# A change to a kernel

A Trainium2 kernel in raw Bass. Each change is traced through the code before it is run; then its result is given, and at the end why.

## The inputs

From the reference program:

~~~python
kernel_name = 'mk_seq_postln_d1_jaxref_r4_a902ff'
_drawn_inputs = setup_inputs
def setup_inputs(seed: int=0):
    np.random.seed(seed)
    _w = jnp.asarray
    def _L0_attn_setup():
        import jax, jax.numpy as jnp
        import numpy as np
        DIM = 256
        N_HEADS = 16
        HEAD_DIM = DIM // N_HEADS
        SCALE = HEAD_DIM ** (-0.5)
        key = jax.random.key(seed)
        k1, k2, k3 = jax.random.split(key, 3)
        x = jax.random.normal(k1, (4, 512, DIM), dtype=jnp.float32)
        w_qkv = jax.random.normal(k2, (DIM, 3 * DIM), dtype=jnp.float32) * DIM ** (-0.5)
        w_proj = jax.random.normal(k3, (DIM, DIM), dtype=jnp.float32) * DIM ** (-0.5)
        b_proj = jnp.zeros((DIM,), dtype=jnp.float32)
        return {'x': x, 'w_qkv': w_qkv, 'w_proj': w_proj, 'b_proj': b_proj}
    _L0_attn_in = _L0_attn_setup()
    def _L0_ffn_setup():
        import jax, jax.numpy as jnp
        import numpy as np
        B, C, D = (2, 512, 256)
        I = 512
        E, K = (8, 2)
        CF = 1.25
        key = jax.random.key(seed)
        k1, k2, k3, k4 = jax.random.split(key, 4)
        scale = 0.02
        return {'hidden_states': jax.random.normal(k1, (B, C, D), jnp.float32), 'Wg': jax.random.normal(k2, (E, D), jnp.float32) * scale, 'W1': jax.random.normal(k3, (E, D, 2 * I), jnp.float32) * scale, 'W2': jax.random.normal(k4, (E, I, D), jnp.float32) * scale}
    _L0_ffn_in = _L0_ffn_setup()
    _d = {'L0_attn_x': _L0_attn_in['x'], 'L0_attn_w_qkv': _L0_attn_in['w_qkv'], 'L0_attn_w_proj': _L0_attn_in['w_proj'], 'L0_attn_b_proj': _L0_attn_in['b_proj'], 'L0_ffn_Wg': _L0_ffn_in['Wg'], 'L0_ffn_W1': _L0_ffn_in['W1'], 'L0_ffn_W2': _L0_ffn_in['W2']}
    _x0 = _d['L0_attn_x']
    _d['L0_attn_x'] = jax.random.normal(jax.random.fold_in(jax.random.key(seed), 1), (32, 512, 256), dtype=_x0.dtype)
    del _x0
    return _d
def setup_inputs(seed=0):
    import zlib
    import numpy as np
    out = dict(_drawn_inputs(seed))
    spreads = {'L0_attn_b_proj': (0.0, 0.1)}
    factors = {'L0_ffn_Wg': 3.652, 'L0_ffn_W1': 3.188, 'L0_ffn_W2': 3.181}
    for name, (base, spread) in spreads.items():
        noise = np.random.default_rng([zlib.crc32(name.encode()), seed]).standard_normal(out[name].shape)
        drawn = base * np.exp(spread * noise) if base else spread * noise
        out[name] = jnp.asarray(drawn.astype(out[name].dtype))
    for name, factor in factors.items():
        out[name] = (out[name] * factor).astype(out[name].dtype)
    return out
~~~

## The kernel

This version passes the check below. Parts that the changes do not touch are left out, as marked.

~~~python
import math
from contextlib import ExitStack
import concourse.bass as bass
from concourse import mybir
P = 128
TILES = 4
SEQ = P * TILES
DIM = 256
KT = DIM // P
HEADS = 16
HD = DIM // HEADS
GROUPS = 4
HG = HEADS // GROUPS
GP = HG * HD
TERMS = 3
# ... lines 16 to 21 stand in the diff
ALL = GROUPS * UNITS
RING = 8
ROWS = 3
EXPERTS = 8
# ... lines 26 to 30 left out
ROW = DIM + 4
C_ID, C_DIFF, C_G1, C_E0 = DIM, DIM + 1, DIM + 2, DIM + 3
COL = 32
# ... lines 34 to 38 left out
ALU = mybir.AluOpType
ACT = mybir.ActivationFunctionType
AX = mybir.AxisListType
# ... lines 42 to 62 stand in the diff
        if isinstance(step_, int):
            STEPS.append(("pair", c_ // TILES, HG * (c_ % TILES) + step_))
# ... lines 65 to 75 stand in the diff
PIECES = [piece_ for n_ in NAMES for piece_ in pieces_of(n_)]
BY_DVE = [piece_ for piece_ in PIECES if piece_[0].rstrip("0123") in BY_DVE_KINDS]
BY_ACT = [piece_ for piece_ in PIECES if piece_ not in BY_DVE]
BANKS = 7
TURNS = []
for kind_, where_, which_ in STEPS:
    if kind_ == "pair":
        TURNS += [("rows", where_ * UNITS + which_), ("cols", where_ * UNITS + which_)]
    elif kind_ == "round":
        TURNS += [("round", piece_) for piece_ in pieces_of(which_)]
# ... lines 86 to 91 stand in the diff
    if not isinstance(value, int) or value > 0:
        engine.wait_ge(sem, value)
def settle(engine, sem):
    engine.sem_inc(sem, 1)
def wait_emptied(engine, s_free, by_and_value):
    by, value = by_and_value
    wait(engine, s_free[by], value)
class Iteration:
# ... lines 100 to 104 left out
        self.known = isinstance(pair, int)
        self.n_seq = n_seq
    def on(self, offset):
        return not self.known or 0 <= self.b + offset < self.n_seq
# ... lines 109 to 116 left out
    def full(self, name, shift=0):
        return self.counted(name, shift, NAMES, lambda name: OFFSET[name])
    def emptied(self, name, shift=0, piece=-1):
        last = pieces_of(name)[piece]
        by = int(last in BY_DVE)
        return by, self.counted(last, shift, BY_DVE if by else BY_ACT, lambda piece: OFFSET[piece[0]])
    def pairs(self, offset):
        return (self.pair + (self.odd + offset) // 2) * 16 + 16
    def last(self):
        return self.known and self.b == self.n_seq + 1
# ... lines 127 to 170 left out
class Plan:
    def __init__(self, sb, n_tokens, cap):
        self.per = cap // SEQ
        self.blank = EXPERTS * self.per
# ... lines 175 to 188 left out
    def column(self, n):
        n_half = self.halves_before(n)
        c = self.whole + n_half if self.is_half(n) else n - n_half
        return slice(c, c + 1)
    def rows(self, engine, n):
        last = 2 * self.blank + 1 if self.is_half(n) else self.blank
        return engine.value_load(self.numbers[0:1, 0, self.column(n)], min_val=0, max_val=last)
    def weights(self, engine, n):
        return engine.value_load(self.numbers[0:1, 1, self.column(n)], min_val=0, max_val=EXPERTS - 1)
    def tiles(self, n):
# ... lines 199 to 205 stand in the diff
    per = cap // SEQ
    assert cap % SEQ == 0 and per % 2 == 0 and per <= n_seq - 4 and (n_seq - 2) * SEQ >= cap
    x_rows = x.rearrange("b (p t) c -> b p (t c)", t=TILES)
    x1_rows = x1_dram.rearrange("(b p t) c -> b p t c", p=P, t=TILES)
    table_rows = table.rearrange("(n p t) c -> n p (t c)", p=P, t=TILES)
    with ExitStack() as ctx:
        def sb(name, shape, dt=F32):
            return ctx.enter_context(nc.sbuf_tensor(name, shape, dt))
        def psum(name, shape):
            return ctx.enter_context(nc.psum_tensor(name, shape, F32))
        def sem(name):
            return ctx.enter_context(nc.semaphore(name))
# ... lines 218 to 220 left out
        stacks = [sb(f"stack{i}", [P, PAIRS, SEQ], F32R) for i in range(2 * GROUPS)]
# ... lines 222 to 224 left out
        ident = sb("ident", [P, P])
        before = sb("before", [P, P], BF16)
# ... lines 227 to 238 left out
        blank = sb("blank", [P, TILES, ROW])
# ... lines 240 to 242 left out
        x_t = sb("x_t", [P, KT, SEQ])
        x_t_hi = sb("x_t_hi", [P, KT, SEQ], F32R)
        x_t_lo = sb("x_t_lo", [P, KT, SEQ], F32R)
        qk = [sb(f"qk{i}", [P, 2, SEQ]) for i in range(2)]
        v_part = sb("v_part", [P, SEQ])
        qk_hi = [sb(f"qk_hi{i}", [P, 4, SEQ], F32R) for i in range(2)]
        qk_lo = [sb(f"qk_lo{i}", [P, 4, SEQ], F32R) for i in range(2)]
        v = [sb(f"v{i}", [P, TILES, HEADS, HD + 1]) for i in range(2)]
        q_stack, k_stack = [[stacks[4 * (g // 2) + 2 * i + g % 2] for g in range(GROUPS)] for i in range(2)]
        peak = [sb(f"peak{i}", [P, UNITS]) for i in range(2)]
# ... lines 253 to 261 stand in the diff
        mv = sb("mv", [P, TILES, 2])
        var_eps = sb("var_eps", [P, TILES])
        rstd = sb("rstd", [P, TILES])
        row = [sb(f"row{i}", [P, TILES, ROW]) for i in range(2)]
        x1_t = sb("x1_t", [P, KT, SEQ])
        logit_t = sb("logit_t", [P, SEQ // 2])
        logit = sb("logit", [P, TILES, EXPERTS])
# ... lines 269 to 292 left out
        s_pad = sem("s_pad")
# ... lines 294 to 296 left out
        s_blank = sem("s_blank")
        s_gate = sem("s_gate")
        s_fill = sem("s_fill")
        s_x = [sem(f"s_x_{parity}") for parity in ("even", "odd")]
        s_xb = sem("s_xb")
        s_stack = [sem(f"s_stack{g}") for g in range(GROUPS)]
        s_aug = [sem(f"s_aug{g}") for g in range(GROUPS)]
# ... lines 304 to 307 left out
        s_cols = sem("s_cols")
        s_exp = sem("s_exp")
        s_pv = sem("s_pv")
        s_pvout = sem("s_pvout")
        s_full = sem("s_full")
        s_free = [sem("s_free_act"), sem("s_free_dve")]
# ... lines 314 to 320 stand in the diff
        s_y = sem("s_y")
        s_route = sem("s_route")
# ... lines 323 to 327 left out
        s_waited_sp, s_waited_pool = sem("s_waited_sp"), sem("s_waited_pool")
        s_waited_pe, s_waited_dve = sem("s_waited_pe"), sem("s_waited_dve")
        weights = Weights(stacks, w2_buf, xs_all, probs, w1, w2, [sem(f"s_raw1_{i}") for i in range(2)], sem("s_raw2"))
# ... lines 331 to 341 left out
        quarters = [flat(tensor, [SEQ // BLOCK, WIDTH]) for tensor in (qk[0], qk[1], blank)]
        meta_rows = [sb(f"meta_rows{i}", [P, TILES, ROW - DIM]) for i in range(RING_X)]
        turned = x_t
        x_hi = [x_t_hi[:], tokens_wide(w_qk_hi)]
        x_lo = [x_t_lo[:], tokens_wide(w_qk_lo)]
        raw1, raw2 = weights.raw1, weights.raw2
        w1_hi, w1_lo, w2_hi, w2_lo = weights.w1_hi, weights.w1_lo, weights.w2_hi, weights.w2_lo
# ... lines 349 to 355 stand in the diff
        s_chunk = [sem(f"s_chunk{i}") for i in range(RING_X)]
        s_early = sem("s_early")
# ... lines 358 to 387 left out
        def _(sp):
            sp.dma_start(xs[0].rearrange("p t c -> p (t c)"), x_rows[0]).then_inc(s_x[0], 16)
            sp.dma_start(w_in[:], w_qkv.rearrange("(k p) n -> p k n", p=P)).then_inc(s_w_in, 16)
            sp.dma_start(w_out[:], w_proj.rearrange("(k p) n -> p k n", p=P)).then_inc(s_weights, 16)
            sp.dma_start(gate_rows[:], w_gate).then_inc(s_weights, 16)
            sp.dma_start(bias[:], b_proj.rearrange("(a n) -> a n", a=1).to_broadcast([P, DIM])).then_inc(s_weights, 16)
            sp.dma_start(xs[1].rearrange("p t c -> p (t c)"), x_rows[1]).then_inc(s_x[1], 16)
            def load_rows(n):
                x_rows, meta = rows_of[plan.tiles(n)]
                rows = plan.rows(sp, n)
                for a in range(QUARTERS):
                    sp.dma_start(quarters[n % RING_X][a * BLOCK:(a + 1) * BLOCK, 0:cols(n) // BLOCK],
                                 x_rows[rows, a]).then_inc(s_chunk[n % RING_X], 16)
                sp.dma_start(meta_rows[n % RING_X][:, 0:plan.tiles(n)], meta[rows]).then_inc(s_chunk[n % RING_X], 16)
            def first_units():
                sp.wait_ge(s_early, 2)
                sp.wait_ge(s_scatter, SCATTERED * (n_seq - 2))
                sp.wait_ge(s_xb, n_seq)
                sp.wait_ge(s_lo, 4 * n_seq)
                sp.wait_ge(s_fill, FILLED)
                load_rows(0)
                weights.load_w1(sp, plan.weights(sp, 0), 0)
                sp.wait_ge(s_pv, n_seq * UNITS)
                weights.load_w1(sp, plan.weights(sp, 1), 1)
                load_rows(1)
                weights.load_w2(sp, plan.weights(sp, 0))
# ... lines 414 to 443 stand in the diff
                        for half_ in range(2):
# ... lines 445 to 469 stand in the diff
            for n in range(n_units):
                if n + 3 < n_units:
# ... lines 472 to 487 left out
        def _(pool):
            pool.memset(ident[:], 0.0).then_inc(s_const, 1)
# ... lines 490 to 530 left out
            def body(it):
                b = it.b
                def add_values(n):
                    if not it.on(1):
                        return
                    wait_emptied(pool, s_free, it.emptied(f"v{n}"))
# ... lines 537 to 539 left out
                def split_x():
                    for n in range(KT if it.on(1) and b >= 0 else 0):
                        wait_emptied(pool, s_free, it.emptied("xT"))
                        pool.tensor_copy(x_t_hi[:, n, :], x_t[:, n, :]).then_inc(s_xhi, 1)
# ... lines 544 to 546 left out
                def split_qk(n):
                    if not it.on(1) or b < 0:
                        return
                    par = (it.odd + 1) % 2
                    wait_emptied(pool, s_free, it.emptied(f"qk{n}"))
                    pool.tensor_tensor(qk[n % 2][:, 0], qk[n % 2][:, 0], qk[n % 2][:, 1], ALU.add).then_inc(s_qk, 1)
                    pool.wait_ge(s_qk, (b + 1) * 4 + (n + 1))
                    pool.tensor_copy(qk_hi[par][:, n, :], qk[n % 2][:, 0]).then_inc(s_hi, 1)
# ... lines 555 to 569 stand in the diff
                    if not it.on(-2):
                        return
                    pool.wait_ge(s_route, (b - 2) * ROUTE + HOT)
                    pool.tensor_tensor(both[:], hot[:, 0:TILES, :], hot[:, TILES:, :], ALU.add).then_inc(s_count, 1)
                    for t in range(1, TILES):
                        counted(t)
                        pool.tensor_tensor(count[:, t, :], count[:, t - 1, :], both[:, t - 1, :],
                                           ALU.add).then_inc(s_count, 1)
                    counted(COUNTED - 1)
                    pool.tensor_tensor(row_count[:], count[:, TILES - 1, :], both[:, TILES - 1, :],
                                       ALU.add).then_inc(s_count, 1)
                def find_slots():
                    if not it.on(-2):
                        return
                    wait_emptied(pool, s_free, it.emptied("place"))
                    for k in range(TOPK):
                        pool.tensor_tensor(hot_pos[:, k * TILES:(k + 1) * TILES, :], hot[:, k * TILES:(k + 1) * TILES, :],
                                           pos_all[:], ALU.mult).then_inc(s_count, 1)
                    if it.last():
                        pool.wait_ge(s_y, 16 * n_seq)
                        add_unit(0)
                    pool.wait_ge(s_route, (b - 1) * ROUTE)
                    pool.tensor_scalar(slot_f[:], chosen[:].rearrange("p k t -> p (k t)"), float(cap), None,
                                       ALU.mult).then_inc(s_count, 1)
                    counted(COUNTED + TOPK + 1)
                    pool.tensor_tensor(slot_f[:], slot_f[:], pos[:], ALU.add).then_inc(s_count, 1)
                    wait(pool, s_scatter, (b - 2) * (16 * TOPK * TILES))
                    counted(SLOTTED)
                    pool.tensor_tensor(slot_f[:], slot_f[:], over[:], ALU.add).then_inc(s_count, 1)
                    counted(SLOTTED + 1)
                    pool.tensor_copy(slot[:], slot_f[:]).then_inc(s_count, 1)
                    pool.tensor_tensor(row[it.odd][:, :, C_G1], e_lead[:], g0[:], ALU.mult).then_inc(s_count, 1)
                    pool.tensor_copy(row[it.odd][:, :, C_E0], chosen[:, 0, :])
                    pool.tensor_copy(row[it.odd][:].bitcast(U32)[:, :, C_ID], token[:])
                    counted(COUNT - 1)
                    pool.tensor_tensor(row[it.odd][:, :, C_DIFF], g0[:], row[it.odd][:, :, C_G1],
                                       ALU.subtract).then_inc(s_count, 1)
                    counted(COUNT)
                    pool.tensor_scalar(token[:], token[:], float(SEQ), None, ALU.add).then_inc(s_token, 1)
# ... lines 609 to 619 left out
                def deviation():
                    if it.on(-1):
                        pool.wait_ge(s_bn, 8 * b)
                        settle(pool, s_waited_pool)
# ... lines 624 to 626 left out
                def normal_rows():
                    if it.on(-1) and not (it.known and b == n_seq):
                        pool.wait_ge(s_pool, 2 * b)
                        wait(pool, s_scatter, (b - 2) * (16 * TOPK * TILES))
                        wait(pool, s_y, (b - 2) * 16)
                        settle(pool, s_waited_pool)
                        for t in range(TILES):
                            pool.tensor_scalar(row[1 - it.odd][:, t, 0:DIM], y[:, t, :], mv[:, t, 0:1], rstd[:, t:t + 1],
                                               ALU.subtract, ALU.mult).then_inc(s_x1, 1)
                def add_bias():
                    if it.on(1):
                        pool.wait_ge(s_x[1 - it.odd], it.pairs(1))
                        if it.on(-1):
                            wait_emptied(pool, s_free, it.emptied("proj1"))
                        pool.tensor_tensor(xb[(it.odd + 1) % 2][:], xs[1 - it.odd],
# ... lines 642 to 672 stand in the diff
            for n in range(1, n_units):
                add_unit(n)
            pool.wait_ge(s_add, added_before(n_units))
        @block.tensor
        def _(pe):
            pe.wait_ge(s_const, 8)
            def wait_bank(it, turn):
                kind, which, ago = it.before(turn)
                if kind == "rows":
                    wait(pe, s_max, (it.b - ago) * ALL + (which + 1))
                elif kind == "cols":
                    g, off = cols_of(which // UNITS)
                    wait(pe, s_exp, (it.b + (off - ago)) * ALL + (UNITS * g + which % UNITS + 1))
                elif kind == "round":
                    wait_emptied(pe, s_free, it.emptied(which[0], -ago, which[1]))
            def round_(it, name):
                b = it.b
                banks = [ps[it.bank(("round", piece))] for piece in pieces_of(name)]
                ps_m = banks[0]
# ... lines 692 to 695 left out
                def result_of(earlier, shift=0):
                    wait_emptied(pe, s_free, it.emptied(earlier, shift))
                def turn_halves(tiles):
                    for i, tile in enumerate(tiles):
                        for a, bank in enumerate(banks):
                            part = slice(a * HALF, (a + 1) * HALF)
                            last = pe.transpose(bank[0:tile.shape[1], i * HALF:(i + 1) * HALF], tile[part],
                                                ident[part, part])
                    return last
# ... lines 705 to 710 left out
                elif kind == "qk":
# ... lines 712 to 721 left out
                    for k in range(KT):
                        for p, (w, tok) in enumerate([(w_qk_hi, x_t_hi), (w_qk_hi, x_t_lo), (w_qk_lo, x_t_hi)]):
                            for a, bank in enumerate(banks):
                                part = slice(a * HALF, (a + 1) * HALF)
                                last = pe.matmul(bank[:], w[part, k, n, :], tok[part, k, :], start=k + p == 0,
                                                 stop=(k, p) == (KT - 1, 2))
                elif kind == "v":
# ... lines 729 to 732 left out
                    for t in range(2):
                        tok = slice((2 * n + t) * P, (2 * n + t + 1) * P)
                        for k in range(KT):
                            for p, (xt, w) in enumerate([(x_t_hi, w_v_hi), (x_t_hi, w_v_lo), (x_t_lo, w_v_hi)]):
                                for a, bank in enumerate(banks):
# ... lines 738 to 753 stand in the diff
                            last = pe.matmul(ps_m[:, t * DIM:(t + 1) * DIM], o_t[:, k, tok], w_out[:, k, :],
                                             start=k == 0, stop=k == KT - 1)
                elif kind == "x1T":
                    pe.wait_ge(s_x1, (b - 1) * TILES)
                    last = turn_halves([row[it.odd][:, t, k * P:(k + 1) * P] for k in range(KT) for t in range(TILES)])
                elif kind == "logit":
                    result_of("x1T")
                    for h in range(2):
                        for k in range(KT):
                            c = COL * (KT * h + k)
                            last = pe.matmul(ps_m[c:c + COL, 0:2 * P].rearrange("p (c q) -> p c q", c=2), gate_t[:, k, :],
                                             x1_t[:, k, :].rearrange("p (c h q) -> p h c q", c=2, h=2)[:, h],
                                             start=True, stop=True)
                elif kind == "logitT":
                    result_of("logit")
                    for c in range(2):
                        last = pe.transpose(ps_m[:, c * P:(c + 1) * P], logit_t[:, c * P:(c + 1) * P], ident[:])
                else:
                    pe.wait_ge(s_count, (b - 2) * COUNT + COUNTED)
                    pe.matmul(ps_m[:, 0:EXPERTS], before[:], row_count[:], start=True, stop=False)
                    last = pe.matmul(ps_m[:, 0:EXPERTS], ones[:], carry[:], start=False, stop=True)
# ... lines 775 to 778 left out
            def hidden(n, f):
                wait(pe, s_mul, n * FT + (f - 1))
                for part in range(2):
                    w_cols = slice(part * FF + f * P, part * FF + (f + 1) * P)
                    i = 0
                    for k in range(KT):
                        for w, xx in ((w1_hi, x_hi), (w1_lo, x_hi), (w1_hi, x_lo)):
                            last = pe.matmul(ps_hid[f % 2][:, part, 0:cols(n)], w[n % 2][k][:, w_cols],
                                             xx[n % 2][:, k, 0:cols(n)], start=i == 0, stop=i == 3 * KT - 1)
                            i += 1
                last.then_inc(s_hid, 1)
            def output(n):
                wait(pe, s_scaled, scaled_before(n))
                pe.wait_ge(s_w2, n + 1)
                pe.wait_ge(s_hlo, n * FT + FT)
                for t in range(plan.tiles(n)):
                    i = 0
                    for f in range(FT):
                        for hh, w in ((h_hi, w2_hi), (h_hi, w2_lo), (h_lo, w2_hi)):
                            last = pe.matmul(ps_out[:, t, :], hh[n % 2][:, f, t * P:(t + 1) * P], w[n % 2][:, f, :],
                                             start=i == 0, stop=i == 3 * FT - 1)
                            i += 1
                last.then_inc(s_out, 1)
            def ready(n):
                pe.wait_ge(s_w1, (n + 1) * KT)
                pe.wait_ge(s_tlo, n * KT + KT)
            def total():
# ... lines 806 to 812 stand in the diff
                hidden(0, 1)
                round_(it, "x1T")
                hidden(0, 2)
                round_(it, "logit")
# ... lines 817 to 884 left out
        def _(act):
# ... lines 886 to 930 left out
            def body(it):
                b = it.b
                def copy_out(out, in_):
                    act.copy(out, in_).then_inc(s_free[0], 1)
                def by_half(x_t, a):
                    return x_t[:].rearrange("p k (t a q) -> p a (k t) q", a=2, q=HALF)[:, a]
                def first_keys():
                    act.wait_ge(s_lo, 2)
                    act.wait_ge(s_pad, 2)
                    for half_ in range(2):
                        part = slice(half_ * (GP // 2), (half_ + 1) * (GP // 2))
                        for r, c in enumerate((qk_hi[0], qk_hi[0], qk_lo[0])):
                            rows = slice(HALF * half_ + HD * r, HALF * half_ + HD * (r + 1))
                            act.dma_start(k_stack[0][rows].bitcast(F32), c[part, 1, :].bitcast(F32)).then_inc(s_stack[0], 16)
                def empty(name):
                    banks = [ps[it.bank(("round", piece))] for piece in pieces_of(name)]
                    kind, n = name.rstrip("0123"), int(name[-1]) if name[-1].isdigit() else 0
                    if kind == "peak":
                        beta = b + OFFSET[name]
                        if n >= 2:
                            act.wait_ge(s_aug[n - 2], (beta + 1) * 32)
                        else:
                            wait(act, s_aug[n + 2], beta * 32)
                    elif kind == "xT":
                        wait(act, s_xlo, b * KT + KT)
                    elif kind == "v":
# ... lines 957 to 964 stand in the diff
                    if kind == "peak":
                        copy_out(peak_rows[n % 2][:], banks[0][0:2 * UNITS, 0:P])
                    elif kind == "qk":
                        for a in range(2):
                            copy_out(qk[n % 2][:, a], banks[a][:])
                    elif kind == "v":
                        copy_out(v[(it.odd + 1) % 2][:, 2 * n:2 * n + 2, :, 0:HD],
                                 banks[0][:].rearrange("p (t h d) -> p t h d", t=2, h=HEADS))
# ... lines 973 to 983 stand in the diff
                    if it.on(off):
                        if j % HG == 0:
                            wait(act, s_pv, (b + off) * 16 + (4 * g + j // HG - 1))
                        act.wait_ge(s_cols, (b + off) * 64 + (16 * g + j + 1))
# ... lines 988 to 999 stand in the diff
                    act.activation(e_lead[:], lead[:], ACT.Exp).then_inc(s_lead, 1)
                if it.last():
# ... lines 1002 to 1018 left out
                    leads()
                    return
# ... lines 1021 to 1027 stand in the diff
                            empty(which)
                    elif where % TILES == 0:
                        values_out(where // TILES)
# ... lines 1031 to 1036 left out
        def _(dve):
            dve.memset(gate_t[:], 0.0).then_inc(s_zero, 1)
            def split_weights(n):
# ... lines 1040 to 1043 left out
                def raws():
                    for g in range(2):
                        for k in range(KT):
                            first = QK_BLOCKS[n] * P + g * GP
# ... lines 1048 to 1072 left out
            C, H, W = plan.n_chunks, plan.n_halves, plan.whole - EARLY
# ... lines 1074 to 1288 left out
            def dve_constants():
# ... lines 1290 to 1294 left out
                for i in range(2):
                    dve.memset(v[i][:, :, :, HD:HD + 1], 1.0)
                dve.memset(ps_pv[:], 0.0)
                dve.memset(carry[:], 0.0)
                dve.memset(count[:, 0, :], 0.0).then_inc(s_zero, 1)
            def body(it):
# ... lines 1301 to 1310 stand in the diff
                    bank = it.bank(("round", (f"proj{n}", 0)))
                    tt = slice(2 * n, 2 * n + 2)
                    if n == 0:
                        wait(dve, s_x1, beta * TILES)
                    dve.tensor_tensor(y[:, tt, :], ps[bank][:].rearrange("p (t c) -> p t c", t=2),
                                      xb[(it.odd + 1) % 2][:, tt, :], ALU.add).then_inc(s_free[1], 1)
                def statistics(n):
                    wait_emptied(dve, s_free, it.emptied(f"proj{n}"))
                    for t in (2 * n, 2 * n + 1):
                        dve.bn_stats(stats[:, t, :], y[:, t, :]).then_inc(s_bn, 1)
                def aggregates(n):
                    dve.wait_ge(s_bn, (b - 1) * 8 + (4 * n + 2))
                    settle(dve, s_waited_dve)
# ... lines 1324 to 1392 left out
                        dve.tensor_reduce(peak[s % 2][:, u:u + 1], ps[it.bank(("rows", n))][:], AX.X, ALU.max,
                                          negate=True).then_inc(s_max, 1)
                def peaks(s, part):
                    g, off = (s - 1) % 4, 0 if s > 0 else -1
                    if it.on(off):
                        parts = peak_parts[g % 2][:].rearrange("p (a r u) -> p a r u", a=2, r=AUG)
                        heads = peak[g % 2][:].rearrange("p (a u) -> p a u", a=2)
                        if part == 0:
                            if (b + off, g) >= (0, 2):
                                dve.wait_ge(s_full, it.full(f"peak{(g - 2) % 4}", -1 if g in (0, 3) else 0))
                            dve.wait_ge(s_max, b * ALL + s * UNITS)
                            dve.tensor_copy(parts[:, :, 0], heads).then_inc(s_phi, 1)
                        else:
                            dve.wait_ge(s_phi, b * GROUPS + s)
                            dve.tensor_tensor(parts[:, :, 1], heads, parts[:, :, 0].bitcast(F32),
                                              ALU.subtract).then_inc(s_parts, 1)
# ... lines 1409 to 1470 left out
                for kind, where, which in STEPS:
                    if kind == "pair":
                        if (where, which) in route and it.on(-2):
                            route[where, which][0](*route[where, which][1:])
# ... lines 1475 to 1482 stand in the diff
                            if (where, which) == (2, 11):
                                turn_rows(0)
                            elif (where, which) in ((2, 14), (2, 15)):
                                low_w1(0, which - 14)
                            elif (where, which) == (3, 1):
                                low_x(0)
                    elif kind == "round" and it.on(OFFSET[which]):
# ... lines 1490 to 1497 left out
                if it.known and b == n_seq:
# ... lines 1499 to 1501 left out
                    for t in range(TILES):
                        dve.tensor_scalar(row[1 - it.odd][:, t, 0:DIM], y[:, t, :], mv[:, t, 0:1], rstd[:, t:t + 1],
                                          ALU.subtract, ALU.mult).then_inc(s_x1, 1)
# ... lines 1505 to 1518 left out
def final_norm(nc, y_dram, out_dram):
# ... lines 1520 to 1523 left out
    with ExitStack() as ctx:
        def sb(name, shape, dt=F32):
            return ctx.enter_context(nc.sbuf_tensor(name, shape, dt))
        def sem(name):
            return ctx.enter_context(nc.semaphore(name))
# ... lines 1529 to 1542 left out
        s_waited_sp, s_waited_act = sem("s_waited_sp_f"), sem("s_waited_act_f")
# ... lines 1544 to 1581 left out
        def _(dve):
            def statistics(i, r, q):
# ... lines 1584 to 1586 left out
                for t in range(TILES):
                    dve.wait_ge(s_bn, i * 8 + (t + 1))
                    settle(dve, s_waited_dve)
                    dve.bn_aggr(mv[r][:, t, :], stats[r][:, t, :]).then_inc(s_bn, 1)
            def normalise(i, r, q):
                dve.wait_ge(s_rstd, i + 1)
                wait(dve, s_store[r], q * 16)
                for t in range(TILES):
                    dve.tensor_scalar(z[r][:, t, :], y[r][:, t, :], mv[r][:, t, 0:1], rstd[r][:, t:t + 1],
                                      ALU.subtract, ALU.mult).then_inc(s_norm, 1)
            def body(i, r, q):
# ... lines 1598 to 1603 left out
                else:
                    normalise(i - 1, RING_Y - 1, q - 1)
            rings(dve, body)
            normalise(n_chunks - 1, RING_Y - 1, n_chunks // RING_Y - 1)
def transformer_layer(nc, x, w_qkv, w_proj, b_proj, w_gate, w1, w2, out):
    n_tokens = x.shape[0] * x.shape[1]
# ... lines 1610 to 1616 stand in the diff
    import concourse.bacc as _bacc
    import numpy as _np
    from concourse.bass_utils import run_bass_kernel_spmd as _run
# ... lines 1620 to 1630 left out
~~~

## The check

Each version is built for the chip and then run in the instruction-level simulator with its race detector on. The run must end, and the outputs must be finite and agree with the reference within bounds. A version can fail by a data race, a semaphore race, a deadlock, NaN or inf, wrong values, a read of memory that it has not written, or a refusal by the build. The simulator fills memory that was never written with NaN and refuses most reads of bytes that still belong to an earlier tile.

## Change 1, to the kernel above

~~~diff
--- before.py
+++ after.py
@@ -16,6 +16,7 @@
 STACK = TERMS * HD
 AUG = 2
 HALF = P // 2
+SLICES = 8
 PAIRS = HG // 2
 UNITS = HG * TILES
 QK_BLOCKS = (0, 2, 1, 3)
@@ -42,21 +43,23 @@
 ORDER = [
     [0, 1, 2, "pv", 3, "xT", "x1T"],
     [0, 1, "pv", 2, 3],
-    [0, "logit", "turn1", 1, 2, 3, "pv"],
+    [0, "logit", 1, 2, 3, "pv"],
     ["peak3", 0, 1, "qk0", 2, 3, "pv"],
     [0, 1, "qk1", 2, 3, "pv", "logitT"],
     [0, 1, 2, "pv", 3, "peak0"],
-    [0, 1, 2, "turn2", "pv", 3],
+    [0, 1, 2, "pv", 3],
     [0, "qk2", 1, 2, 3, "pv"],
     [0, 1, "qk3", 2, 3, "pv"],
     [0, 1, "v0", 2, 3, "pv"],
-    [0, 1, 2, "turn3", 3, "peak1", "pv"],
-    ["place", 0, 1, "oT", "pv", 2, 3],
+    [0, 1, 2, 3, "peak1", "pv"],
+    ["place", 0, 1, "pv", 2, 3],
     [0, "proj0", 1, 2, 3, "pv"],
     [0, 1, "proj1", 2, 3, "pv"],
-    [0, "turn0", 1, 2, 3, "pv"],
+    [0, 1, 2, 3, "pv"],
     ["peak2", 0, 1, "v1", 2, 3, "pv"],
 ]
+TURNED = (11, 42)
+LEADS = (2, 4)
 STEPS = []
 for c_, order_ in enumerate(ORDER):
     for step_ in order_:
@@ -65,11 +68,11 @@
         else:
             STEPS.append(("values" if step_ == "pv" else "round", c_, step_))
 NAMES = [step_[2] for step_ in STEPS if step_[0] == "round"]
-OFFSETS = {"xT": 1, "qk": 1, "v": 1, "turn": -1, "oT": -1, "proj": -1, "peak": 0,
+OFFSETS = {"xT": 1, "qk": 1, "v": 1, "proj": -1, "peak": 0,
            "x1T": -2, "logit": -2, "logitT": -2, "place": -2}
 OFFSET = {n: OFFSETS[n.rstrip("0123")] for n in NAMES}
-OFFSET["turn0"], OFFSET["peak3"] = 0, -1
-HALVED = ("xT", "x1T", "oT", "qk", "v")
+OFFSET["peak3"] = -1
+HALVED = ("xT", "x1T", "qk", "v")
 BY_DVE_KINDS = ("proj", "place", "logitT")
 def pieces_of(name):
     return [(name, i) for i in range(2 if name.rstrip("0123") in HALVED else 1)]
@@ -86,6 +89,8 @@
 PLACE = {turn: i for i, turn in enumerate(TURNS)}
 def cols_of(s):
     return (s + 2) % 4, -1 if s < 2 else 0
+def values_of(s):
+    return cols_of(s - 1) if s else (1, -1)
 def rows_unit(j):
     return 1 - j % 2, j // (2 * TILES), j % (2 * TILES) // 2
 def wait(engine, sem, value):
@@ -199,7 +204,7 @@
         return TILES // 2 if self.is_half(n) else TILES
     def tiles_before(self, n):
         return sum(self.tiles(i) for i in range(n))
-def attention_and_experts(nc, x, w_qkv, w_proj, b_proj, w_gate, w1, w2, x1_dram, table):
+def attention_and_experts(nc, x, w_qkv, w_proj, b_proj, w_gate, w1, w2, x1_dram, table, pv_dram, inv_dram):
     n_seq = x.shape[0]
     n_tokens = x1_dram.shape[0]
     cap = (table.shape[0] - SEQ) // EXPERTS
@@ -253,9 +258,9 @@
         peak_parts = [sb(f"peak_parts{i}", [P, 2 * UNITS], F32R) for i in range(2)]
         peak_rows = [sb(f"peak_rows{i}", [2 * UNITS, P]) for i in range(2)]
         pv = sb("pv", [P, SEQ])
-        pv_t = sb("pv_t", [P, SEQ])
-        rsum = sb("rsum", [P, UNITS])
-        o = sb("o", [P, TILES, DIM])
+        sums = [sb(f"sums{k}", [HALF, SEQ // SLICES]) for k in range(KT)]
+        inverse = [sb(f"inverse{k}", [HALF, SEQ // SLICES]) for k in range(KT)]
+        inverse_rows = sb("inverse_rows", [P, SEQ])
         o_t = sb("o_t", [P, KT, SEQ])
         y = sb("y", [P, TILES, DIM])
         stats = sb("stats", [P, TILES, 6])
@@ -314,7 +319,9 @@
         s_xhi, s_xlo = sem("s_xhi"), sem("s_xlo")
         s_hi, s_lo = sem("s_hi"), sem("s_lo")
         s_qk, s_v = sem("s_qk"), sem("s_v")
-        s_rsum, s_o = sem("s_rsum"), sem("s_o")
+        s_sums, s_pv_rows, s_o_rows = sem("s_sums"), sem("s_pv_rows"), sem("s_o_rows")
+        s_inverse, s_inverse_out, s_inverse_in = sem("s_inverse"), sem("s_inverse_out"), sem("s_inverse_in")
+        s_o = sem("s_o")
         s_bn = sem("s_bn")
         s_pool = sem("s_pool")
         s_x1 = sem("s_x1")
@@ -349,7 +356,7 @@
         hid, act_in = [[values[:].rearrange("p t h d -> p (t h d)")[:, i * SEQ:(i + 1) * SEQ] for i in range(2)]
                        for values in v]
         h_hi, h_lo = qk_hi, qk_lo
-        out = [o, y]
+        out = [o_t[:].rearrange("p k n -> p (k n)").rearrange("p (t c) -> p t c", c=DIM), y]
         gate = [sb(f"gate{i}", [P, TILES]) for i in range(2)]
         gate_part = sb("gate_part", [P, TILES])
         out_token = [sb(f"out_token{i}", [P, TILES], U32) for i in range(2)]
@@ -414,30 +421,62 @@
                 load_rows(2)
             def body(it):
                 b = it.b
-                if it.last():
-                    first_units()
-                for s in range(4):
+                def values_out(s):
+                    g, off = values_of(s)
+                    if it.on(off):
+                        n, k, a = (b + off) * GROUPS + g, g // 2, g % 2
+                        sp.wait_ge(s_pvout, n + 1)
+                        wait(sp, s_inverse, (b + off) * KT + (k - 1))
+                        sp.dma_start(sums[k][32 * a:32 * a + 32],
+                                     pv[HD:P:32].rearrange("h (j n) -> h j n", j=SLICES)).then_inc(s_sums, 16)
+                        wait(sp, s_o_rows, 16 * (n - 3))
+                        sp.dma_start(pv_dram[g], pv[:]).then_inc(s_pv_rows, 16)
+                def values_in(s):
+                    g, off = values_of(s)
+                    if it.on(off):
+                        n, k, a = (b + off) * GROUPS + g, g // 2, g % 2
+                        sp.wait_ge(s_pv_rows, 16 * (n + 1))
+                        if b + off > 0:
+                            sp.wait_ge(s_full, it.full("proj1", off))
+                        sp.dma_start(o_t[HALF * a:HALF * (a + 1), k],
+                                     pv_dram[g].rearrange("(h r) n -> h r n", r=32)[:, 0:HD]).then_inc(s_o_rows, 16)
+                def inverse_out(k):
+                    if it.on(-1):
+                        n = (b - 1) * KT + k
+                        sp.wait_ge(s_inverse, n + 1)
+                        wait(sp, s_inverse_in, 16 * n)
+                        sp.dma_start(inv_dram[k].rearrange("h (j n) -> (h j) n", j=SLICES),
+                                     inverse[k][:]).then_inc(s_inverse_out, 16)
+                def inverse_in(k):
+                    if it.on(-1):
+                        n = (b - 1) * KT + k
+                        sp.wait_ge(s_inverse_out, 16 * (n + 1))
+                        wait(sp, s_o, n)
+                        heads = inv_dram[k].rearrange("(h a) n -> h a n", a=1)
+                        sp.dma_start(inverse_rows[:], heads.to_broadcast([P // HD, HD, SEQ])).then_inc(s_inverse_in, 16)
+                def stacks(s, half_):
                     g, off = (s + 1) % 4, 0 if s < 3 else 1
                     if it.on(off):
-                        wait(sp, s_cols, (b + (off - 1)) * 64 + (UNITS * (g + 1)))
-                        settle(sp, s_waited_sp)
                         first_seq = it.known and b + off == 0
-                        sp.wait_ge(s_lo, 2 * (g // 2) + 2 if first_seq else (b + off) * 4 + 4)
-                        if first_seq:
-                            sp.wait_ge(s_pad, 2 * g + 2)
+                        if half_ == 0:
+                            wait(sp, s_cols, (b + (off - 1)) * 64 + (UNITS * (g + 1)))
+                            settle(sp, s_waited_sp)
+                            sp.wait_ge(s_lo, 2 * (g // 2) + 2 if first_seq else (b + off) * 4 + 4)
+                            if first_seq:
+                                sp.wait_ge(s_pad, 2 * g + 2)
                         par = (it.odd + off) % 2
                         m, first = g // 2, GP * (g % 2)
                         hi, lo = qk_hi[par], qk_lo[par]
-                        for half_ in range(2):
-                            part = slice(first + half_ * (GP // 2), first + (half_ + 1) * (GP // 2))
-                            for r, (a, c) in enumerate([(hi, hi), (lo, hi), (hi, lo)]):
-                                rows = slice(HALF * half_ + HD * r, HALF * half_ + HD * (r + 1))
-                                sp.dma_start(q_stack[g][rows].bitcast(F32),
-                                             a[part, 2 * m, :].bitcast(F32)).then_inc(s_stack[g], 16)
-                                if first_seq and g == 0:
-                                    continue
-                                sp.dma_start(k_stack[g][rows].bitcast(F32),
-                                             c[part, 2 * m + 1, :].bitcast(F32)).then_inc(s_stack[g], 16)
+                        part = slice(first + half_ * (GP // 2), first + (half_ + 1) * (GP // 2))
+                        for r, (a, c) in enumerate([(hi, hi), (lo, hi), (hi, lo)]):
+                            rows = slice(HALF * half_ + HD * r, HALF * half_ + HD * (r + 1))
+                            sp.dma_start(q_stack[g][rows].bitcast(F32),
+                                         a[part, 2 * m, :].bitcast(F32)).then_inc(s_stack[g], 16)
+                            if first_seq and g == 0:
+                                continue
+                            sp.dma_start(k_stack[g][rows].bitcast(F32),
+                                         c[part, 2 * m + 1, :].bitcast(F32)).then_inc(s_stack[g], 16)
+                def peaks(s):
                     g, off = (s - 1) % 4, 0 if s > 0 else -1
                     if it.on(off):
                         wait_emptied(sp, s_free, it.emptied(f"peak{g}"))
@@ -445,25 +484,60 @@
                             rows = slice(HALF * half_ + STACK, HALF * half_ + STACK + AUG)
                             sp.dma_start(q_stack[g][rows].bitcast(F32),
                                          peak_rows[g % 2][half_ * UNITS:(half_ + 1) * UNITS]).then_inc(s_aug[g], 16)
-                    if s == 0 and it.on(-2):
+                def store_rows():
+                    if it.on(-2):
                         wait(sp, s_x1, (b - 1) * TILES)
                         settle(sp, s_waited_sp)
                         sp.dma_start(x1_rows[b - 2], row[it.odd][:, :, 0:DIM]).then_inc(s_y, 16)
-                    if s == 3 and it.on(2) and not (it.known and b < 0):
+                def load_x():
+                    if it.on(2) and not (it.known and b < 0):
                         wait(sp, s_xb, b + 1)
                         settle(sp, s_waited_sp)
                         if it.on(0):
                             sp.wait_ge(s_full, it.full("xT", -1))
                             settle(sp, s_waited_sp)
                         sp.dma_start(xs[it.odd].rearrange("p t c -> p (t c)"), x_rows[b + 2]).then_inc(s_x[it.odd], 16)
+                def fill(s):
                     if it.filling:
-                        if it.known:
-                            sp.wait_ge(s_blank, 2)
+                        sp.wait_ge(s_blank, 2)
                         for e in (2 * s, 2 * s + 1):
                             sp.dma_start(table_rows[b + e * per],
                                          blank[:].rearrange("p t c -> p (t c)")).then_inc(s_fill, 16)
-                    if s == 3 and it.known and b == per - 1:
-                        sp.dma_start(table_rows[EXPERTS * per], blank[:].rearrange("p t c -> p (t c)")).then_inc(s_fill, 16)
+                        if s == 3 and b == per - 1:
+                            sp.dma_start(table_rows[EXPERTS * per],
+                                         blank[:].rearrange("p t c -> p (t c)")).then_inc(s_fill, 16)
+                if it.last():
+                    first_units()
+                stacks(0, 0)
+                values_out(0)
+                stacks(0, 1)
+                peaks(0)
+                inverse_out(0)
+                values_in(0)
+                inverse_in(0)
+                store_rows()
+                fill(0)
+                stacks(1, 0)
+                values_out(1)
+                stacks(1, 1)
+                peaks(1)
+                values_in(1)
+                fill(1)
+                stacks(2, 0)
+                values_out(2)
+                stacks(2, 1)
+                inverse_out(1)
+                values_in(2)
+                inverse_in(1)
+                peaks(2)
+                fill(2)
+                stacks(3, 0)
+                values_out(3)
+                stacks(3, 1)
+                load_x()
+                peaks(3)
+                values_in(3)
+                fill(3)
             iterations(sp, n_seq, body, per)
             sp.wait_ge(s_w1, KT)
             weights.load_w1(sp, plan.weights(sp, 2), 0)
@@ -555,15 +629,11 @@
                     pool.wait_ge(s_hi, (b + 1) * 4 + (n + 1))
                     pool.tensor_tensor(qk_lo[par][:, n, :], qk[n % 2][:, 0], qk_hi[par][:, n, :].bitcast(F32),
                                        ALU.subtract).then_inc(s_lo, 1)
-                def normalise(g):
-                    name = f"turn{g}"
-                    if it.on(OFFSET[name]):
-                        pool.wait_ge(s_rsum, (b + OFFSET[name]) * GROUPS + (g + 1))
-                        pool.tensor_tensor(
-                            o[:, :, g * GP:(g + 1) * GP].rearrange("p t (h d) -> p t h d", h=HG),
-                            pv_t[:].rearrange("p (t h d) -> p t h d", t=TILES, h=HG)[:, :, :, 0:HD],
-                            rsum[:].rearrange("p (t h a) -> p t h a", t=TILES, a=1).to_broadcast([P, TILES, HG, HD]),
-                            ALU.mult).then_inc(s_o, 1)
+                def normalise(k):
+                    if it.on(-1):
+                        pool.wait_ge(s_o_rows, 16 * ((b - 1) * GROUPS + 2 * k + 2))
+                        pool.wait_ge(s_inverse_in, 16 * ((b - 1) * KT + (k + 1)))
+                        pool.tensor_tensor(o_t[:, k, :], o_t[:, k, :], inverse_rows[:], ALU.mult).then_inc(s_o, 1)
                 def counted(n):
                     pool.wait_ge(s_count, (b - 2) * COUNT + n)
                 def count_experts():
@@ -642,31 +712,28 @@
                                            bias[:].rearrange("p (a c) -> p a c", a=1).to_broadcast([P, TILES, DIM]),
                                            ALU.add).then_inc(s_xb, 1)
                 if it.known and b == n_seq:
+                    normalise(0)
+                    count_experts()
+                    find_slots()
                     normalise(1)
-                    count_experts()
-                    normalise(2)
-                    normalise(3)
-                    find_slots()
                     deviation()
                     scatter(0)
                     scatter(1)
                     return
                 split_x()
-                normalise(1)
                 split_qk(0)
+                normalise(0)
                 split_qk(1)
                 count_experts()
-                normalise(2)
                 split_qk(2)
                 split_qk(3)
                 add_values(0)
-                normalise(3)
                 find_slots()
+                normalise(1)
                 scatter(0)
                 scatter(1)
                 deviation()
                 normal_rows()
-                normalise(0)
                 add_values(1)
                 add_bias()
             iterations(pool, n_seq, body, per)
@@ -738,16 +805,9 @@
                                     part = slice(a * HALF, (a + 1) * HALF)
                                     last = pe.matmul(bank[:, t * DIM:(t + 1) * DIM], xt[part, k, tok], w[part, k, :],
                                                      start=k + p == 0, stop=(k, p) == (KT - 1, 2))
-                elif kind == "turn":
-                    pe.wait_ge(s_pvout, (b + OFFSET[name]) * GROUPS + (n + 1))
-                    for t in range(TILES):
-                        last = pe.transpose(ps_m[:, t * P:(t + 1) * P], pv[:, t * P:(t + 1) * P], ident[:])
-                elif kind == "oT":
-                    pe.wait_ge(s_o, (b + OFFSET["oT"]) * GROUPS + GROUPS)
-                    last = turn_halves([o[:, t, k * P:(k + 1) * P] for k in range(KT) for t in range(TILES)])
                 elif kind == "proj":
                     if n == 0:
-                        result_of("oT")
+                        pe.wait_ge(s_o, (b - 1) * KT + KT)
                     for t in range(2):
                         tok = slice((2 * n + t) * P, (2 * n + t + 1) * P)
                         for k in range(KT):
@@ -806,7 +866,7 @@
                 pe.wait_ge(s_route, (n_seq - 1) * ROUTE + CARRIED)
                 pe.matmul(ps_pv[:, 0:EXPERTS], ones[:], carry[:], start=True, stop=True).then_inc(s_total, 1)
             def last_sequence(it):
-                for by, name in enumerate(("oT", "proj1")):
+                for name in ("logit", "peak3", "proj1"):
                     wait_emptied(pe, s_free, it.emptied(name, -1))
                 ready(0)
                 hidden(0, 0)
@@ -957,8 +1017,6 @@
                         wait(act, s_v, (b + 1) * 2 + n)
                     elif kind == "qk":
                         wait(act, s_lo, (b + 1) * 4 + (n - 1))
-                    elif kind == "turn":
-                        wait(act, s_o, (b + OFFSET[name]) * GROUPS + n)
                     if name == "qk3" and b < 0:
                         first_keys()
                     act.wait_ge(s_full, it.full(name))
@@ -973,11 +1031,9 @@
                         copy_out(v_part[:], banks[1][:])
                     elif kind == "logit":
                         copy_out(logit_t[:], banks[0][:, 0:2 * P])
-                    elif kind == "turn":
-                        copy_out(pv_t[:], banks[0][:])
                     else:
                         for a in range(2):
-                            copy_out(by_half({"xT": x_t, "x1T": x1_t, "oT": o_t}[kind], a),
+                            copy_out(by_half({"xT": x_t, "x1T": x1_t}[kind], a),
                                      banks[a][:].rearrange("p (i q) -> p i q", q=HALF))
                 def exponential(s, j):
                     g, off = cols_of(s)
@@ -988,12 +1044,12 @@
                         act.activation(probs[:, j % RING, :], ps[it.bank(("cols", s * UNITS + j))][:], ACT.Exp,
                                        scale=SCALE).then_inc(s_exp, 1)
                 def values_out(s):
-                    g, off = cols_of(s - 1) if s else (1, -1)
+                    g, off = values_of(s)
                     if it.on(off):
-                        act.wait_ge(s_pv, (b + off) * 16 + (4 * g + 4))
-                        before_ = {0: ("turn0", -1), 1: ("turn1", 0), 2: ("turn2", 0), 3: ("turn3", 0)}[s]
-                        if (b + off) * 4 + g > 0:
-                            act.wait_ge(s_full, it.full(*before_))
+                        n = (b + off) * GROUPS + g
+                        act.wait_ge(s_pv, 4 * n + 4)
+                        wait(act, s_sums, 16 * n)
+                        wait(act, s_pv_rows, 16 * n)
                         act.copy(pv[:], ps_pv[:]).then_inc(s_pvout, 1)
                 def leads():
                     act.wait_ge(s_route, (b - 2) * ROUTE + LED)
@@ -1021,7 +1077,7 @@
                 for kind, where, which in STEPS:
                     if kind == "pair":
                         exponential(where, which)
-                        if where == 2 and which == 4 and it.on(-2):
+                        if (where, which) == LEADS and it.on(-2):
                             leads()
                     elif kind == "round":
                         if pieces_of(which)[0] in BY_ACT and it.on(OFFSET[which]):
@@ -1301,10 +1357,11 @@
                 b = it.b
                 def full(name):
                     dve.wait_ge(s_full, it.full(name))
-                def turn(name, g):
-                    beta = b + OFFSET[name]
-                    dve.wait_ge(s_free[0], it.emptied(name)[1])
-                    dve.reciprocal(rsum[:], pv_t[:].rearrange("p (u d) -> p u d", d=32)[:, :, HD]).then_inc(s_rsum, 1)
+                def inverses(k):
+                    if it.on(-1):
+                        dve.wait_ge(s_sums, 16 * ((b - 1) * GROUPS + 2 * k + 2))
+                        wait(dve, s_inverse_out, 16 * ((b - 1) * KT + (k - 1)))
+                        dve.reciprocal(inverse[k][:], sums[k][:]).then_inc(s_inverse, 1)
                 def project(n):
                     beta = b - 1
                     full(f"proj{n}")
@@ -1475,8 +1532,8 @@
                         reduction(where, which)
                         if which in (1, 2):
                             peaks(where, which - 1)
-                        if which == 11 and it.on(-1 if where < 3 else 0):
-                            turn(f"turn{(where + 1) % 4}", (where + 1) % 4)
+                        if UNITS * where + which in TURNED:
+                            inverses(TURNED.index(UNITS * where + which))
                         if (where, which) in norm and it.on(-1):
                             norm[where, which][0](norm[where, which][1])
                         if it.known and b == n_seq:
@@ -1610,7 +1667,9 @@
     cap = n_tokens * TOPK * 5 // 4 // EXPERTS
     x1 = nc.dram_tensor("x1", [n_tokens, DIM], F32).ap()
     table = nc.dram_tensor("expert_rows", [EXPERTS * cap + SEQ, ROW], F32).ap()
-    attention_and_experts(nc, x, w_qkv, w_proj, b_proj, w_gate, w1, w2, x1, table)
+    pv_rows = nc.dram_tensor("pv_rows", [GROUPS, P, SEQ], F32).ap()
+    inverse_sums = nc.dram_tensor("inverse_sums", [KT, HEADS // KT, SEQ], F32).ap()
+    attention_and_experts(nc, x, w_qkv, w_proj, b_proj, w_gate, w1, w2, x1, table, pv_rows, inverse_sums)
     final_norm(nc, x1, out.rearrange("b s c -> (b s) c"))
 _INS = ["L0_attn_x", "L0_attn_w_qkv", "L0_attn_w_proj", "L0_attn_b_proj", "L0_ffn_Wg", "L0_ffn_W1", "L0_ffn_W2"]
 def kernel(**inputs):
~~~

### Trace

1. Hunks in order.
- Constants: `SLICES = 8`; `turn*` and `oT` leave ORDER and OFFSETS, and `oT` leaves HALVED; `TURNED = (11, 42)`, `LEADS = (2, 4)`, `values_of`.
- Signature: `pv_dram`, `inv_dram`.
- SBUF: `pv_t`, `rsum`, `o` go; `sums`, `inverse` (2 x [64,64]) and `inverse_rows` [128,512] come. `out[0]` becomes a view of `o_t`.
- Semaphores: six new, `s_rsum` gone.
- SP: body split into helpers, with DMAs pv→sums, pv→DRAM→o_t, inverse→DRAM→inverse_rows; `fill` loses `it.known`.
- Pool: `normalise(k)` multiplies `o_t` in place; call order changes.
- PE: turn/oT gone, `proj` waits `s_o`; `last_sequence` waits change.
- ACT: turn copies gone; `values_out` waits `s_sums` and `s_pv_rows`.
- DVE: `inverses(k)`. DRAM tensors are added.

2. Space. Removed per partition: 2048+64+4096 = 6208 bytes. Added: 512+512+2048 = 3072. SBUF shrinks. Five more semaphores net.

3. Layout of the values. `pv` row 32h+d holds head h, value d; row 32h+16 is the sum. `pv_dram[g]` as "(h r) n" with `[:, 0:HD]` is [4,16,512], 64 rows, into `o_t[64a:64a+64, k]`. For g=3, k=1 and a=1: channels 192..255, heads 12..15. Columns stay t*128+p, as the old transpose pair left them. The values match what `w_out[:, k]` expects.

4. Layout of the sums. `pv[16:128:32]` gives rows 16, 48, 80, 112, each as 8x64, into `sums[k][32a:32a+32]`, so row 32a+8h+j. `inv_dram[k]` as "(h j) n" puts row 8H+j at head H=4a+h. The broadcast [8,1,512] to [8,16,512] fills partition 16H+d. A DMA carries these; the partition step is in dim 0. Unequal shapes with equal counts already occur in `peak_rows` [16,128] into [2,2,512]. `dve.reciprocal` acts on plain [64,64]; Pool touches SBUF only.

5. Numbering. `values_of` gives (1,-1),(2,-1),(3,-1),(0,0), so n in body b is 4b-3, 4b-2, 4b-1, 4b; body 0 gives n=0, body 1 gives 1,2,3,4. ACT before copy n waits `s_sums` and `s_pv_rows` at 16n, so both DMA readers of copy n-1 are complete and only one DMA per semaphore is in flight.

6. Reuse of `sums[k]`: the overwrite for sequence q waits `s_inverse >= 2q+k-1`; inverses(k) of q-1 is number 2(q-1)+k, reaching exactly that. `inverse[k]`: DVE waits `s_inverse_out` at 16(2q+k-1), the earlier store of the same k. `inv_dram[k]` waits 16n of `s_inverse_in`. `inverse_rows` waits `s_o >= n`. Each overwrite has its reader.

7. Reuse of `o_t`: `values_in` waits `it.full("proj1", off)` for b+off > 0. For g=0 of sequence 1, body 1, shift 0, that is proj1 of sequence 0. For g=1 in body 2, shift -1, it is proj1 run in body 1, also sequence 0. proj0 precedes proj1 on PE.

8. Can `s_o_rows` be met by the wrong DMA? `normalise(0)` waits for 2 of a sequence's 4, and SP's `s_o_rows` wait ahead of load n+1 does not count load n. The Trainium skill's DMA page says two DMAs in flight sharing a semaphore can fill each other's count, so by the count alone this is weak. `pv_dram` reuse at 16(n-3) has the same weakness. The unchanged `s_y` has the same form of wait: `normal_rows` waits (b-2)*16 while store b-2 may be in flight, and store b-2 waits for normal rows that waited for b-3 stores. The check accepts that on the same SP queue. This remains a residual risk, small under this check.

9. Deadlock in a middle body. SP: stacks half 0 of g=1, then `values_out(0)` on ACT's copy at c=0, which needs only g=1 values of b-1. Group 1 rows are needed at c=4. `peaks(0)` waits peak3 at c=3; group 3 columns begin at c=4. `inverse_out(0)` waits DVE unit 11 (c=2), fed by sums of g=0,1. `inverse_out(1)` waits unit 42 (c=10), fed by `values_out(2)` at c=8. `peaks(2)` follows, peak1 at c=10, used from c=12. No cycle there.

10. Body n_seq. DVE's `turn_rows(0)` at (2,11) presumably needs rows from SP's `first_units`, in the next body. SP must first pass `inverse_out(1)`, on DVE unit 42 = (2,10). That is one unit before (2,11), so it closes. `inverse_in(1)` needs only normalise(0).

11. Pool now runs `find_slots` before `normalise(1)`, while proj0 at c=12 waits `s_o >= (b-1)*2+2`. `find_slots` waits place emptied (c=11) and `s_route >= (b-1)*ROUTE`. A route step placed on DVE after (3,0) would lock, since DVE waits proj0's `s_full` there. The `route` table is left out; no printed line shows such a step. This is the main open ordering.

12. `last_sequence`: oT's wait vanishes. Could hidden(0,0) hit banks still read by exponentials of body n_seq after peak3? proj1 needs `s_o`, which needs `s_o_rows` of g=3, which needs ACT's copy at c=8, after all exponentials of s=0,1. ACT order covers logit and peak3. Closed by `pe.wait_ge(s_o, (b - 1) * KT + KT)`.

13. TURNS shrinks from 159 to 153. If `bank` is place modulo 7, x1T and logit keep banks 3,4 and 1, while logitT moves 2→1 and place 5→2. Overlap with `ps_hid` in the last body depends on left-out lines; not judged.

14. `out[0]` over `o_t`: 1024 floats as 4x256. Its writer follows PE output(0), after the last proj1, so that order holds. `fill`: the old last block needed `it.known` at b == per-1, so that body is known already; the extra `s_blank` wait is harmless.

15. Neighbours: the DVE turn wait on `s_free[0]` went with `pv_t`; PE's `s_pvout` wait went too, its reader now SP. ACT still waits `s_pv` 4n+4, and the PE guard on ps_pv is untouched by the diff.

16. Weighing. Data layouts and every printed reuse hold. Open are the route placement against find_slots (step 11), last-body banks (13) and the shared count (8), none shown to fail. The riskiest new access is the DMA into `o_t`, closed by the wait on proj1's `s_full`. The forecast is a pass, with deadlock as the next likeliest.

Verdict before the run: it passes the check (chance of passing: 70 in 100).

### Result

The version failed with a semaphore race.

~~~text
SemaphoreRace: SP (I-210) increments semaphore 139:s_o_rows from 32 to 48 and is not ordered after Pool (I-10048)'s wait for it >= 32, which can be met by SP (I-154) (incremented it to 16), SP (I-182) (incremented it to 32) and also by SP (I-182) (incremented it to 32) and this update: on hardware the wait may pass after either.
~~~

## Trying a fix

Step 8 found this. Pool's `s_o_rows >= 32` is `normalise(0)` of sequence 0; SP's 32-to-48 is load n=2. The `16 * (n - 3)` wait leaves load n-1 open. Raising it to `16 * n` orders each load after all earlier ones and mends the `pv_dram` reuse.

~~~diff
--- before.py
+++ after.py
@@ -430,5 +430,5 @@
                         sp.dma_start(sums[k][32 * a:32 * a + 32],
                                      pv[HD:P:32].rearrange("h (j n) -> h j n", j=SLICES)).then_inc(s_sums, 16)
-                        wait(sp, s_o_rows, 16 * (n - 3))
+                        wait(sp, s_o_rows, 16 * n)
                         sp.dma_start(pv_dram[g], pv[:]).then_inc(s_pv_rows, 16)
                 def values_in(s):
~~~

SP issues `values_in` for n-1 before it reaches `values_out` for n, so the stronger wait needs nothing issued later and adds no cycle. Load n then follows all increments that either waiter counted, and only one load is in flight. No space or count changes. The left-out `route` steps against `find_slots`, and the banks of the last body, may still hide a second fault; neither is shown to fail, so a pass is likely. Chance of passing: 77 in 100.

The patched version passed the check.

The run confirms that the SP wait clears the report and that the later sequences finish; it was not run on a chip. The patch cures the fault. It gives up any overlap of store n with load n-1, even for odd n, where `normalise` counts both loads anyway. "mends the `pv_dram` reuse" overstates: `inverse_in(1)` and proj1's wait already order those stores once Pool's wait is sound. No other printed place is shown to need mending.

## Why change 1 failed

An increment that a wait did not count is safe when ordered after the wait, or after the increments that the wait counted. The message applies this rule. The Trainium skill's DMA page gives the reason: the completion increments of two DMAs in flight can together fill a count.

Before the change `o` was filled by Pool's own multiply behind `s_rsum`, which DVE raised, and no DMA stood in that path.

The trace in hindsight. Step 8 asked the exact question and named `normalise(0)`, then closed it with "The check accepts that on the same SP queue" and "small under this check". That rested on an analogy with `s_y`, whose full ordering was never traced, and a shared queue does not order completions. Listing the waits before load 2 would have shown that none counts load 1's increment or follows Pool's wait. Step 16 then counted the place as open and forecast a pass.

Step 8 also overstated the `pv_dram` weakness. Before store n=4, SP has passed `inverse_in(1)`, which waits `s_o >= 1`, so loads 0 and 1 are done once Pool's own wait is sound. Stores n=5 to 7 follow a load that waited for proj1.

The other suspicion, `s_y`, is unchanged in the patched version. No run reported it, and whether another chain orders it was not settled. Step 5 holds for `s_sums` and `s_pv_rows`. The ordering left open in step 11 and the banks in step 13 brought no failure in the patched run.

To carry over. When several DMAs raise one semaphore and a wait wants only the first ones, find the line that keeps the next DMA from being issued until those have landed or the wait has passed. Issue order on one queue, or a similar semaphore in passing code, does not supply it.
